# A change to a kernel

A Trainium2 kernel in raw Bass. Each change is traced through the code before it is run; then its result is given, and at the end why.

## The inputs

From the reference program:

~~~python
kernel_name = 'mk_gnn_preln_d2_gnn_r8_d529f2'
~~~

The reference program's inputs, by name, type and shape:

~~~text
x: float32 [6250, 512]
src: int32 [100000]
dst: int32 [100000]
L0_gnn_W: float32 [8, 512, 64]
L0_gnn_att_w: float32 [8, 128]
L1_gnn_norm1_g: float32 [512]
L1_gnn_norm1_b: float32 [512]
L1_gnn_norm2_g: float32 [512]
L1_gnn_norm2_b: float32 [512]
L1_gnn_W_conv: float32 [512, 512]
L1_gnn_b_conv: float32 [512]
L1_gnn_Wq: float32 [512, 512]
L1_gnn_Wk: float32 [512, 512]
L1_gnn_Wv: float32 [512, 512]
L1_gnn_Wo: float32 [512, 512]
L1_gnn_proj: float32 [256, 64]
~~~

## The kernel

This version passes the check below. Parts that the changes do not touch are left out, as marked.

~~~python
from contextlib import ExitStack
import concourse.bass as bass
from concourse import mybir
P = 128
F32 = mybir.dt.float32
BF16 = mybir.dt.bfloat16
I32 = mybir.dt.int32
I16 = mybir.dt.int16
ALU = mybir.AluOpType
ACT = mybir.ActivationFunctionType
AX_X = mybir.AxisListType.X
N = 6250
E = 100000
D = 512
KD = D // P
H, O = 8, 64
TILES = (N + P - 1) // P
LAST = N - (TILES - 1) * P
HO = O + 1
ACC_W = H * HO
ROW_W = ACC_W + H
# ... lines 22 to 25 left out
COLS = 1024
# ... lines 27 to 40 left out
AD_W = 14 * D
assert EDGE_ROWS * EDGE_COLS == E and 2 * PAD_COLS >= LOT - 1 and 2 * TILES <= P and P * COLS == 1 << ALL_BITS
SB = COLS // P
LOTS = SB // 2
ROWS = -(-(E + TILES * (LOT - 1)) // COLS)
# ... lines 46 to 48 left out
CH = 2 * SB
# ... lines 50 to 53 left out
MAXN = 256
NT = MAXN // P
M = 256
MT = M // P
DH = 64
# ... lines 59 to 61 left out
        self.sem, self.names, self.n = sem, list(names), 0
        self.at = {name: i + 1 for i, name in enumerate(self.names)}
        assert len(self.at) == len(self.names)
    def done(self, instruction, name):
        assert self.names[self.n] == name, (self.names[self.n], name)
        self.n += 1
        instruction.then_inc(self.sem, 1)
    def wait(self, engine, name):
        engine.wait_ge(self.sem, self.at[name])
def build(nc, x, src, dst, W0, att_w, norm1_g, norm1_b, norm2_g, norm2_b, W_conv, b_conv, Wq, Wk, Wv, Wo, proj, out):
    with ExitStack() as ctx:
# ... lines 73 to 76 left out
        def sem(name):
            return ctx.enter_context(nc.semaphore(name))
        v, s, g, pet = nc.vector, nc.scalar, nc.gpsimd, nc.tensor
# ... lines 80 to 83 left out
        x1_table = nc.dram_tensor("x1_table", (TILES * P, D), F32).ap()
        h1_table = nc.dram_tensor("h1_table", (TILES * P, D), F32).ap()
        acc = sb("acc", [P, TILES, ACC_W], F32)
        big = sb("big", [P, BIG_W], F32)
        minorA = sb("minorA", [P, SB, P], I16)
        minorB = sb("minorB", [P, SB, P], I16)
        nodeB = sb("nodeB", [P, SB, P], BF16)
        tables = sb("tables", [P, 2, LOTS, P], I32)
        tileA = tables[0:1, 0, :, :].rearrange("p a r -> p (a r)").rearrange("p (r a) -> p r a", a=LOTS)
        onehot = sb("onehot", [P, 2, SB, P], F32)
        onehotT0 = sb("onehotT0", [P, COLS], BF16)
        nodes_all = sb("nodes_all", [P, 2, COLS], BF16)
        tileB = tables[0:1, 1, :, :].rearrange("p a r -> p (a r)").bitcast(I16).rearrange("p (r b) -> p r b", b=SB)
        withinB = onehot[:, 1, :, :].rearrange("p b n -> p (b n)")
        tile_of_chunk = tables[0:1, :, :, :].rearrange("p n a r -> p (n a r)").rearrange("p (r b) -> p r b", b=SB)
        def load_tiles(engine, table, row, first=0):
# ... lines 100 to 109 left out
        ones = sb("ones", [P, H], F32)
# ... lines 111 to 130 left out
        small = sb("small", [P, 96], F32)
        def part_of(at, width):
            return big[:, at:at + width]
        rows_flat = part_of(0, SB * D)
        rows2_flat = part_of(SB * D, SB // 2 * D)
        ad_flat = part_of(SB * D + SB // 2 * D, AD_W)
        keys_flat = part_of(SB * D + SB // 2 * D + AD_W, 2 * COLS)
        wk_flat = part_of(SB * D + SB // 2 * D + AD_W + 2 * COLS, 2 * COLS)
        rows = rows_flat.rearrange("p (a b) -> p a b", b=D)
        rows2 = rows2_flat.rearrange("p (a b) -> p a b", b=D)
        keys = keys_flat.rearrange("p (a c) -> p a c", c=COLS)
        wk = wk_flat.rearrange("p (a c) -> p a c", c=COLS)
# ... lines 143 to 146 left out
        acc_flat = acc[:, :, :].rearrange("p t w -> p (t w)")
        look_flat = look_space[:, :]
        look = look_flat[:, 0:TILES * 3 * H].rearrange("p (t n h) -> p t n h", t=TILES, n=3)
        oh_flat = onehot[:, :, :, :].rearrange("p a b c -> p (a b c)")
# ... lines 151 to 170 left out
        psA = pb("psA", [P, COLS], F32)
        psB = pb("psB", [P, COLS], F32)
        psCD = pb("psCD", [P, 3 * 512], F32)
        psC, psD = psCD[:, 0:COLS], psCD[:, COLS:3 * 512]
        psE = pb("psE", [P, 512], F32)
# ... lines 176 to 206 left out
        for flat, at in spaces.values():
# ... lines 208 to 237 left out
        nodes_spread = sem("nodes_spread")
        acc_zeroed = sem("acc_zeroed")
# ... lines 240 to 246 stand in the diff
            def __init__(self, name, bufs, ps, copied, own_stages):
                self.bufs, self.ps, self.copied = bufs, ps, copied
                self.step, self.turned = sem("sort_step" + name), sem("turned" + name)
# ... lines 250 to 298 left out
        lot_added = sem("lot_added")
        ADD_CREDIT = 2
# ... lines 301 to 317 left out
        def wait_count(engine, signal, value):
            if not isinstance(value, int) or value > 0:
                engine.wait_ge(signal, value)
        x_in = [sem(f"x_in{q}") for q in range(4)]
        x_last = sem("x_last")
        zeroed = sem("zeroed")
# ... lines 324 to 334 stand in the diff
        h1_blocked = sem("h1_blocked")
# ... lines 336 to 343 stand in the diff
            return psB[:, k * (P + 1):(k + 1) * (P + 1)] if k < KD - 1 else psB[:, D:D + P + 1]
        GROUPS = [(0, 2), (2, 8), (8, 16), (16, 24), (24, 32), (32, 40), (40, 45), (45, TILES)]
# ... lines 346 to 353 stand in the diff
        bnst = moment_space[:, 0:6 * TILES].rearrange("p (t c) -> p t c", c=6)
        mean1, var1, dif1 = (moment_space[:, 320 + 64 * n:320 + 64 * n + TILES] for n in range(3))
        def load_nodes(sp, r, q):
            sp.dma_start(nodes_all[:, q, :], slot_nodes[r, :].broadcast_to([P, COLS])).then_inc(row_loaded[q], 16)
        def load_masks(sp, b):
            sp.dma_start(breaks[:, b.k, 0:P], mask_table[bass.ds(b(P, 0), P), :]).then_inc(masks_in[b.k], 16)
            sp.dma_start(chunk_marks[0:H, b.k, :, :], chunk_table[:, bass.ds(b(CH, 0), CH)].unsqueeze(0)
                         .broadcast_to([H, 2, CH])).then_inc(masks_in[b.k], 16)
        def layer0_sync(sp):
# ... lines 363 to 383 left out
                next_nodes(batch(BATCHES - 1), q)
            for q in range(2):
# ... lines 386 to 391 stand in the diff
            sp.wait_ge(zeroed, 1)
# ... lines 393 to 416 stand in the diff
            def gather_batch(b, under_sort=False):
                for q in range(2):
# ... lines 419 to 421 left out
                    for a in range(LOTS):
                        pool.wait_ge(lot_ps, b(LB, q * LOTS + a + 1))
# ... lines 424 to 435 left out
            def scale_sums(t):
                row = head_cols[:, bass.ds(t, 1), :, 0:O].rearrange("p a h o -> p (a h) o")
# ... lines 438 to 500 left out
        def layer0_vector(dve, link, links):
# ... lines 502 to 558 left out
            def rescale(b, tile):
                dve.wait_ge(lot_added, b(LB, ADD_CREDIT))
                row = head_cols[:, bass.ds(tile, 1), :, :].rearrange("p a h w -> p (a h) w")
# ... lines 562 to 710 left out
            pass_batch(batch(BATCHES - 1), None)
            layer1_tensor(pe)
# ... lines 713 to 722 stand in the diff
        ones_mat = maxd_flat[:, 0:P]
        ones_heads = iota_pad[:, 0:P]
        look_f32 = look_flat.bitcast(F32)
        hT = rows2_flat[:, 2 * D:2 * D + KD * MAXN].rearrange("p (k n) -> p k n", k=KD)
        qT = nodes_all[:, :, :].rearrange("p q c -> p (q c)").bitcast(F32).rearrange("p (j n) -> p j n", j=KD)
        kT = oh_flat[:, 0:KD * MAXN].rearrange("p (j n) -> p j n", j=KD)
        q_squares = oh_flat[:, 1024:1024 + KD * MAXN]
# ... lines 730 to 738 stand in the diff
        hA = look_f32[:, 0:NT * D].rearrange("p (t d) -> p t d", t=NT)
        hattn = hA
# ... lines 741 to 747 left out
        kmd = stat[:, 2, 8:16]
        zden = stat[:, 2, 16:20]
        Wqkv_loaded = sem("Wqkv_loaded")
        proj_loaded = sem("proj_loaded")
        Wo_loaded = sem("Wo_loaded")
        Wc_loaded = sem("Wc_loaded")
        vec_loaded = sem("vec_loaded")
# ... lines 755 to 791 stand in the diff
        assert RING1 == 4
        class Row:
# ... lines 794 to 805 left out
        CHUNKS1 = ROWS1 * SB
        BLOCKS1 = -(-CHUNKS1 // P)
        counts_ps, tile_cols = psC[:, 0:SB], psC[:, SB:SB + BLOCKS1]
        node_numbers = psC[:, D:D + P]
        countsT_ps = psC[:, 0:D].bitcast(BF16)
# ... lines 811 to 817 stand in the diff
        counted1 = sem("counted1")
        counts_kept = sem("counts_kept")
        deg_step = sem("deg_step")
        DEG_AT = {name: n + 1 for n, name in enumerate(["tile_row", "tile_cols", "tile_marks", "countsT_ps", "countsT",
# ... lines 822 to 873 left out
        tbuf = oh_flat[:, 0:4 * D].rearrange("p (q d) -> p q d", q=4)
        def w_by_block(w):
            return w.rearrange("(k p) d -> p k d", p=P)
# ... lines 877 to 886 stand in the diff
            SPE.wait(sp, "wo")
            for vector, place in ((norm2_g, g2c), (norm2_b, b2c)):
                sp.dma_start(place, vector.rearrange("(k p) -> p k", p=P), allow_slow_non_contiguous=True).then_inc(g2_loaded, 16)
            sp.wait_ge(lot1_added, ADD1_CREDIT + ROWS1 * SB)
            for q in range(2):
                sp.dma_start(h_in[:, q, :], h1_table[q * P:(q + 1) * P, :]).then_inc(hc_in[q], 16)
            def load_x1(t):
                sp.dma_start(x1_places[t % AHEAD], x1_table[t * P:(t + 1) * P, :]).then_inc(x1_in[t % AHEAD], 16)
# ... lines 895 to 901 left out
            sp.dma_start(h_in[:, 0, :], h1_table[(TILES - 1) * P:TILES * P, :]).then_inc(hc_in[0], 16)
# ... lines 903 to 909 left out
                if t + AHEAD < TILES:
                    load_x1(t + AHEAD)
# ... lines 912 to 932 stand in the diff
                        g.indirect_dma_start(rows_l1[SB * r.place + b], None, h1_table,
                                             bass.IndirectOffsetOnAxis(ap=idx[:, r.place, b:b + 1], axis=0)).then_inc(h_arrived[r.place][hf], 16)
# ... lines 935 to 965 left out
        def layer1_scalar(act, link, links, put_indices):
            done = SACT.done
            def make_h1(target, t):
                row = acc[:, t, 0:D]
                if len(target.shape) == 3:
                    row = row.rearrange("p (k c) -> p k c", k=KD)
                return s.activation(target, row, ACT.Relu, scale=stat[:, 3, t:t + 1], bias=stat[:, 1, t:t + 1])
            def deviations(n):
                first, end = GROUPS[n]
# ... lines 975 to 990 stand in the diff
            def exp_k(h):
                SDVE.wait(act, "bk")
                for t in range(NT):
                    ins = s.activation(uk[:, h, t, :], uk[:, h, t, :], ACT.Exp, bias=bias_k[:, 2 * h + t:2 * h + t + 1])
                done(ins, f"ek{h}")
            def exp_q(h):
                SDVE.wait(act, f"bq{h}")
                if h >= 2:
                    SPE.wait(act, f"qfT{h - 2}")
# ... lines 1000 to 1004 left out
            for t in range(NT):
                act.wait_ge(rstd1_ready, 1)
                make_h1(hA[:, t, :], t).then_inc(hA_ready, 1)
            for t in range(NT):
# ... lines 1009 to 1068 stand in the diff
                for u in range(2):
                    act.wait_ge(h_arrived[r.place][u], r.turn(64, 64))
# ... lines 1071 to 1073 left out
                s.copy(counts[:, bass.ds(r(SB, 0), SB)], counts_ps).then_inc(counts_kept, 1)
            act.sem_inc(counts_kept, 1)
            each_row(act, 0, next_indices)
            act.wait_ge(deg_step, DEG_AT["countsT_ps"])
# ... lines 1078 to 1105 left out
        def layer1_vector(dve, link, links):
            done = SDVE.done
            def make_x1(t, xt):
                row = acc[:, t, 0:D].rearrange("p (h o) -> p h o", h=H)
# ... lines 1110 to 1115 left out
            def group_variance(n):
                first, end = GROUPS[n]
# ... lines 1118 to 1128 left out
            def group_rstd(n):
                first, end = GROUPS[n]
# ... lines 1131 to 1134 left out
            at_slot = [0]
            def x1_slots(n):
                for t in range(at_slot[0], at_slot[0] + n):
                    if t < TILES - 1:
                        dve.wait_ge(x_in[t % 4], 16 * (t // 4 + 1))
                        make_x1(t, xin[:, t % 4, :])
                    if t == TILES - 1:
                        dve.wait_ge(x_last, 16)
                        make_x1(t, xlast)
                    if 0 < t <= TILES:
                        row_moments(t - 1)
                    for g_n, (first, end) in enumerate(GROUPS):
                        if t == end:
                            group_variance(g_n)
                        if t == end + (g_n > 0):
                            group_rstd(g_n)
                at_slot[0] += n
# ... lines 1152 to 1154 left out
            def max_q(h):
                SPE.wait(dve, f"uq{h}")
# ... lines 1157 to 1159 left out
                SDVE.wait(dve, f"mq{h}")
                done(v.scalar_tensor_tensor(bias_q[:, 2 * h:2 * h + 2], m, -1.0, dg[:, 2 * h:2 * h + 2],
                                            ALU.mult, ALU.subtract), f"bq{h}")
            def shift_k(h):
                SACT.wait(dve, f"ek{h}")
# ... lines 1165 to 1212 stand in the diff
                ins.then_inc(bn1_step, 1)
                if wait:
                    dve.wait_ge(bn1_step, k[0])
            for h in hs:
                if h < H - 1:
# ... lines 1218 to 1225 stand in the diff
                done(v.tensor_scalar(z, av[:, :, DH], KEPS, None, ALU.add), f"zd{h}")
                SDVE.wait(dve, f"zd{h}")
                done(v.reciprocal(z, z), f"zr{h}")
                SDVE.wait(dve, f"zr{h}")
# ... lines 1230 to 1236 stand in the diff
                    step(v.tensor_tensor(squares_on_diagonal[:, KD - 1, :], gram_ps(KD - 1)[:, 0:P], ident, ALU.mult), False)
# ... lines 1238 to 1260 stand in the diff
                                nodeB[:, :, bass.ds(r(1, 0), 1)].broadcast_to([P, SB, P]),
                                ALU.is_equal).then_inc(onehot1_ready, 1)
            SPE.wait(dve, "aT")
            make_onehot(Row(None, 0))
# ... lines 1265 to 1282 stand in the diff
                    if b % 4 == 0:
                        tiles = load_tiles(dve, tile_of_chunk, r(1, 0), b)
# ... lines 1285 to 1365 left out
            finish(TILES - 1, 0)
        def layer1_tensor(pe):
# ... lines 1368 to 1376 stand in the diff
                j, o = h // 2, DH * (h % 2)
                for t in range(NT):
                    ins = pet.matmul(psA[:, h % 2 * 512 + t * M:h % 2 * 512 + (t + 1) * M], tT[o:o + DH, j, t * P:(t + 1) * P],
                                     projT[o:o + DH, :], start=True, stop=True)
                done(ins, f"{name}{h}")
            def sum_kv(h):
                SDVE.wait(pe, f"kf{h}")
                if h >= 1:
                    SDVE.wait(pe, f"kv{h - 1}")
                for mt in range(MT):
                    c = h % 2 * 256 + mt * (DH + 1)
                    for t in range(NT):
                        ins = pet.matmul(psD[:, c:c + DH + 1], uk[:, h, t, mt * P:(mt + 1) * P], values[:, t, h, :],
                                         start=(t == 0), stop=(t == NT - 1))
                done(ins, f"kv{h}")
            pe.wait_ge(hA_ready, NT)
            for k in range(KD):
                for t in range(NT):
                    ins = pet.transpose(psC[:, k * MAXN + t * P:k * MAXN + (t + 1) * P], hA[:, t, k * P:(k + 1) * P], ident)
            done(ins, "hT")
            for t in range(NT):
# ... lines 1398 to 1409 stand in the diff
                done(ins, f"v{t}")
            SACT.wait(pe, "qT")
            pe.wait_ge(proj_loaded, 32)
# ... lines 1413 to 1418 stand in the diff
                    for t in range(NT):
                        c = 512 + n * 16 + 4 * j + t
                        at = j * MAXN + t * P
# ... lines 1422 to 1454 stand in the diff
                    SACT.wait(pe, f"qfT{h - 2}")
                for mt in range(MT):
                    for t in range(NT):
# ... lines 1458 to 1478 stand in the diff
                    turn_q(h + 1)
            SDVE.wait(pe, f"at{H - 1}")
            SACT.wait(pe, f"eq{H - 1}")
            for k in range(KD):
# ... lines 1483 to 1493 stand in the diff
            ins.then_inc(deg_step, 1)
            SACT.wait(pe, "aT")
# ... lines 1496 to 1501 left out
            SACT.wait(pe, "wo")
# ... lines 1503 to 1621 left out
            def link(ins):
                links[0] += 1
                ins.then_inc(act_link, 1)
                act.wait_ge(act_link, links[0])
# ... lines 1626 to 1705 left out
            def link(ins):
                links[0] += 1
                ins.then_inc(dve_link, 1)
                dve.wait_ge(dve_link, links[0])
# ... lines 1710 to 2040 left out
~~~

## The check

Each version is built for the chip and then run in the instruction-level simulator with its race detector on. The run must end, and the outputs must be finite and agree with the reference within bounds. A version can fail by a data race, a semaphore race, a deadlock, NaN or inf, wrong values, a read of memory that it has not written, or a refusal by the build. The simulator fills memory that was never written with NaN and refuses most reads of bytes that still belong to an earlier tile.

## Change 1, to the kernel above

~~~diff
--- before.py
+++ after.py
@@ -240,7 +240,6 @@
         sortB_done = sem("sortB_done")
         hold = sem("hold")
         look_ready = sem("look_ready")
-        done = sem("done")
         DENSE_PAIRS = TILES // 2
         CROSSINGS = 2 * (ALL_BITS - ROW_BITS)
         class Sort:
@@ -324,11 +323,17 @@
         normed = sem("normed")
         moments = sem("moments")
         x1_ready = sem("x1_ready")
-        x1_stored = sem("x1_stored")
+        x1_stored = [sem(f"x1_stored{n}") for n in range(2)]
+        CLEARED = (0, 30, TILES)
+        LAST_CLEAR = 40
+        SUMMED = tuple(range(17, 46, 3))
+        h1_summed = sem("h1_summed")
+        def products(t):
+            return t - sum(u < t for u in SUMMED)
         var1_ready = sem("var1_ready")
         rstd1_ready = sem("rstd1_ready")
         h1_ready = sem("h1_ready")
-        h1_stored = [sem(f"h1_stored{q}") for q in range(4)]
+        h1_stored = [sem(f"h1_stored{q}") for q in range(6)]
         den_ready = sem("den_ready")
         x_scaled = sem("x_scaled")
         hA_ready = sem("hA_ready")
@@ -336,8 +341,10 @@
         ones_set = sem("ones_set")
         grams = sem("grams")
         xin = rows[:, 0:4, :]
-        xlast = ad_flat[:, 12 * D:13 * D]
-        hout = ad_flat[:, 0:4 * D].rearrange("p (q d) -> p q d", q=4)
+        xlast = ad_flat[:, 13 * D:14 * D]
+        hout = [ad_flat[:, n * D:(n + 1) * D] for n in range(4)] + [minorA[:, :, :].rearrange("p b r -> p (b r)").bitcast(F32),
+                                                                    onehotT0[:, :].bitcast(F32)]
+        KEPT = len(hout)
         BLOCKED = 3
         h1_blocks = rows_flat[:, 4 * D:4 * D + BLOCKED * KD * (P + 1)].rearrange("p (q k c) -> p q k c", q=BLOCKED, k=KD)
         def gram_ps(k):
@@ -346,8 +353,7 @@
         def group_of(t):
             return next(n for n, (first, end) in enumerate(GROUPS) if first <= t < end)
         def h1_store_slot(t):
-            first, end = GROUPS[group_of(t)]
-            return min(TILES - 1, end + 3 + (3 * (t - first) + 3) // 4)
+            return (8, 9, 15, 17, 20, 22, 25, 27)[t] if t < 8 else min(TILES - 1, 28 + t)
         QUADS = TILES // 4
         assert TILES == 4 * QUADS + 1
         moment_space = alphas[:, :, :].rearrange("p t c -> p (t c)")[:, P:]
@@ -386,6 +392,9 @@
                 sp.wait_ge(row_loaded[q], 16 * (BATCHES + 1))
             for k in range(2):
                 sp.wait_ge(masks_in[k], 32 * ((BATCHES + 1 - k) // 2))
+            sp.wait_ge(lot_added, ADD_CREDIT + (ROWS - 2) * LOTS)
+            for w, place in ((Wq, Wq_s), (Wk, Wk_s), (Wv, Wv_s)):
+                sp.dma_start(place, w_by_block(w)).then_inc(Wqkv_loaded, 16)
             sp.wait_ge(lot_added, ADD_CREDIT + ROWS * LOTS)
             for q in range(4):
                 sp.dma_start(xin[:, q, :], x[q * P:(q + 1) * P, :]).then_inc(x_in[q], 16)
@@ -393,24 +402,24 @@
             sp.dma_start(xlast[0:LAST, :], x[(TILES - 1) * P:N, :]).then_inc(x_last, 16)
             def store_h1(t):
                 sp.wait_ge(h1_ready, t + 1)
-                sp.dma_start(h1_table[t * P:(t + 1) * P, :], hout[:, t % 4, :]).then_inc(h1_stored[t % 4], 16)
-            for w, place in ((Wq, Wq_s), (Wk, Wk_s), (Wv, Wv_s)):
-                sp.dma_start(place, w_by_block(w)).then_inc(Wqkv_loaded, 16)
+                sp.dma_start(h1_table[t * P:(t + 1) * P, :], hout[t % KEPT]).then_inc(h1_stored[t % KEPT], 16)
+            for u in range(2):
+                sp.dma_start(proj_s[:, :, u, :], proj.rearrange("(t p) d -> p t d", p=P)).then_inc(proj_loaded, 16)
             for t in range(TILES):
                 sp.wait_ge(x1_ready, t + 1)
-                sp.dma_start(x1_table[t * P:(t + 1) * P, :], acc[:, t, 0:D]).then_inc(x1_stored, 16)
+                sp.dma_start(x1_table[t * P:(t + 1) * P, :], acc[:, t, 0:D]).then_inc(
+                    x1_stored[sum(t >= end for end in CLEARED[1:])], 16)
                 if t + 4 < TILES - 1:
                     sp.dma_start(xin[:, t % 4, :], x[(t + 4) * P:(t + 5) * P, :]).then_inc(x_in[t % 4], 16)
                 for u in range(TILES):
                     if h1_store_slot(u) == t:
                         store_h1(u)
-                if t in (2, 4):
-                    sp.dma_start(proj_s[:, :, t // 4, :], proj.rearrange("(t p) d -> p t d", p=P)).then_inc(proj_loaded, 16)
-                if t == 18:
+                if t == 30:
+                    SPE.wait(sp, "v1")
                     sp.dma_start(Wo_s, w_by_block(Wo)).then_inc(Wo_loaded, 16)
                 if t == 24:
                     sp.dma_start(g1c, norm1_g.rearrange("(k p) -> p k", p=P), allow_slow_non_contiguous=True).then_inc(vec_loaded, 16)
-                if t == 30:
+                if t == 28:
                     sp.dma_start(b1c, norm1_b.rearrange("(k p) -> p k", p=P), allow_slow_non_contiguous=True).then_inc(vec_loaded, 16)
             layer1_sync(sp)
         def layer0_gpsimd(pool):
@@ -713,10 +722,11 @@
         def blocks(flat_view):
             return flat_view.rearrange("p (k d) -> p k d", k=KD)
         Wc_s = blocks(ad_flat[:, 0:KD * D])
-        Wq_s = blocks(ad_flat[:, 4 * D:8 * D])
-        Wk_s = blocks(ad_flat[:, 8 * D:12 * D])
-        Wv_s = blocks(wk[:, :, :].rearrange("p a c -> p (a c)"))
-        Wo_s = blocks(keys[:, :, :].rearrange("p a c -> p (a c)"))
+        SPARE = CH * ROW_W - (SB + SB // 2) * D
+        Wq_s = blocks(ad_flat[:, SPARE:SPARE + 4 * D])
+        Wk_s = blocks(ad_flat[:, SPARE + 4 * D:SPARE + 8 * D])
+        Wv_s = Wo_s = blocks(keys[:, :, :].rearrange("p a c -> p (a c)"))
+        assert SPARE + 8 * D <= 13 * D
         proj_s = rows2_flat[:, 0:2 * MT * DH].rearrange("p (t u d) -> p t u d", t=MT, u=2)
         projT = pad_keys[:, :].bitcast(F32)
         maxd_flat = maxd[:, :, :].rearrange("p t h -> p (t h)")
@@ -730,9 +740,8 @@
         values = wk_flat[:, 0:NT * H * (DH + 1)].rearrange("p (t h d) -> p t h d", t=NT, h=H)
         uk = ad_flat[:, 4 * D:12 * D].rearrange("p (h t m) -> p h t m", h=H, t=NT)
         qfT = rows2_flat[:, 2 * D:2 * D + 2 * MT * MAXN].rearrange("p (q t n) -> p q t n", q=2, t=MT)
-        kvs = minorA[:, :, :].rearrange("p b r -> p (b r)").bitcast(F32)[:, 0:2 * MT * (DH + 1)].rearrange(
-            "p (q t d) -> p q t d", q=2, t=MT)
-        select_last = look_f32[:, NT * D:NT * D + P]
+        kvs = look_f32[:, 0:H * MT * (DH + 1)].rearrange("p (h t d) -> p h t d", h=H, t=MT)
+        select_last = look_f32[:, H * MT * (DH + 1):H * MT * (DH + 1) + P]
         attnT = oh_flat[:, 1024:1024 + KD * MAXN].rearrange("p (k n) -> p k n", k=KD)
         qf = oh_flat[:, 1024:2048].rearrange("p (q t m) -> p q t m", q=2, t=NT)
         attn = oh_flat[:, 0:NT * D].rearrange("p (t d) -> p t d", t=NT)
@@ -755,37 +764,36 @@
         bc_loaded = sem("bc_loaded")
         hs = range(H)
         SPE = Steps(sem("att_pe"), ["hT", "qT", "kT", "v0", "v1", "projT", "diag"] + [f"uk{h}" for h in hs] +
-                    ["uq0", "uq1", "kmT", "kmB", "kv0", "qfT0"] +
-                    [n for h in hs for n in ([f"uq{h + 2}"] if h < H - 2 else []) +
-                     ([f"kv{h + 1}"] if h < H - 1 else []) + [f"at{h}"] +
+                    ["uq0", "uq1", "kmT", "kmB"] + [f"kv{h}" for h in hs] + ["columns", "qfT0"] +
+                    [n for h in hs for n in ([f"uq{h + 2}"] if h < H - 2 else []) + [f"at{h}"] +
                      ([f"qfT{h + 1}"] if h < H - 1 else [])] + ["aT", "wo", "last"])
         SACT = Steps(sem("att_act"), ["hT", "qT", "kT", "projT", "sq"] + [f"uk{h}" for h in hs] + [f"ek{h}" for h in hs] +
                      ["eq0", "eq1"] + [n for h in hs for n in [f"qfT{h}"] + ([f"eq{h + 2}"] if h < H - 2 else [])] +
-                     ["aT", "wo"])
+                     ["aT", "list0", "list1", "list2", "wo"])
         SDVE = Steps(sem("att_dve"), ["ones", "v0", "v1", "diag", "sel", "ones_mat"] + [f"mk{h}" for h in hs] +
-                     ["km", "kmd", "bk", "mq0", "bq0", "mq1", "bq1"] + [f"kf{h}" for h in hs] + ["qf0", "kv0"] +
+                     ["km", "kmd", "bk", "mq0", "bq0", "mq1", "bq1"] + [f"kf{h}" for h in hs] + ["qf0"] + [f"kv{h}" for h in hs] + ["columns"] +
                      [n for h in hs for n in ([f"qf{h + 1}"] if h < H - 1 else []) +
-                      ([f"mq{h + 2}", f"bq{h + 2}"] if h < H - 2 else []) + ([f"kv{h + 1}"] if h < H - 1 else []) +
-                      [f"zd{h}", f"zr{h}", f"at{h}"]] + ["hat0", "hat1"])
+                      ([f"mq{h + 2}", f"bq{h + 2}"] if h < H - 2 else []) + [f"zd{h}", f"zr{h}", f"at{h}"]] + ["hat0", "hat1"])
         colsum = stat[:, 1, 0:8]
         vecs = alphas[:, :, :].rearrange("p t c -> p (t c)")
         g1c, b1c = vecs[:, 0:KD], vecs[:, 4:4 + KD]
         mean_c, var_c, scale_c, shift_c, sd_c = (vecs[:, 8 + 4 * n:12 + 4 * n] for n in range(5))
         shift_rows, bias_rows = (ad_flat[:, (4 + n) * D:(5 + n) * D] for n in range(2))
-        shift_wide = minorA[:, :, :].rearrange("p b r -> p (b r)").bitcast(F32).rearrange("p (k m) -> p k m", k=KD)
+        shift_wide = moment_space[:, 0:D].rearrange("p (k m) -> p k m", k=KD)
         y_ps = psB[:, :].rearrange("p (q d) -> p q d", q=2)
         bn1_sd = sem("bn1_sd")
         bn1_step = sem("bn1_step")
-        VAR_STEP = 9
+        VAR_STEP = 11
         squares_on_diagonal = moment_space[:, 0:D].rearrange("p (k c) -> p k c", k=KD)
         bn1_shift = sem("bn1_shift")
         bn1_ps = sem("bn1_ps")
-        acc_cleared = sem("acc_cleared")
-        tiles_listed = sem("tiles_listed")
+        column_sums = [oh_flat[:, n * D:(n + 1) * D] for n in range(2)]
+        square = wk_flat[:, NT * H * (DH + 1):NT * H * (DH + 1) + D]
+        columns, columns_kept = psE[:, 496:496 + 2 * KD], small[:, 80:80 + 2 * KD]
         rows_l1 = [place[:, D * n:D * (n + 1)] for place, count in (
-            (rows_flat, 8), (ad_flat[:, 6 * D:], 8), (rows2_flat, 4), (wk_flat, 4), (keys_flat, 4),
-            (nodes_all[:, :, :].rearrange("p q c -> p (q c)").bitcast(F32), 2),
-            (minorA[:, :, :].rearrange("p b r -> p (b r)").bitcast(F32), 1), (onehotT0[:, :].bitcast(F32), 1))
+            (rows_flat, 8), (ad_flat[:, 6 * D:], 8), (wk_flat, 4), (rows2_flat, 2),
+            (minorA[:, :, :].rearrange("p b r -> p (b r)").bitcast(F32), 1), (onehotT0[:, :].bitcast(F32), 1),
+            (rows2_flat[:, 2 * D:], 2), (nodes_all[:, :, :].rearrange("p q c -> p (q c)").bitcast(F32), 2), (keys_flat, 4))
             for n in range(count)]
         RING1 = len(rows_l1) // SB
         CYCLE = 3 * RING1
@@ -811,7 +819,7 @@
         deg_ps = psC[:, D - P // 2:D - P // 2 + TILES]
         counts = vecs[:, 256:].bitcast(BF16)[:, 0:CHUNKS1]
         countsT = ad_flat[:, 8 * D:9 * D].bitcast(BF16)
-        tile_row = counts[0:1, :]
+        tile_row = tables[0:1, 0, :, :].rearrange("p a r -> p (a r)").bitcast(BF16)[:, 0:CHUNKS1]
         tile_marks = maxd_flat[:, P:].bitcast(BF16)[:, 0:BLOCKS1 * TILES].rearrange("p (k t) -> p k t", t=TILES)
         def count_blocks():
             return [(k, min(P, CHUNKS1 - k * P)) for k in range(BLOCKS1)]
@@ -877,10 +885,11 @@
         def row_of(vector):
             return vector.rearrange("(u c) -> u c", u=1)
         def wait_h1_stored(engine):
-            for q in range(4):
-                engine.wait_ge(h1_stored[q], 16 * (QUADS + (q == 0)))
+            for q in range(KEPT):
+                engine.wait_ge(h1_stored[q], 16 * len(range(q, TILES, KEPT)))
         def layer1_sync(sp):
             wait_h1_stored(sp)
+            sp.wait_ge(h1_summed, 3 * len(SUMMED) + 2)
             sp.dma_start(Wc_s, w_by_block(W_conv)).then_inc(Wc_loaded, 16)
             SPE.wait(sp, f"kv{H - 1}")
             sp.dma_start(bias_rows, row_of(b_conv).broadcast_to([P, D])).then_inc(bc_loaded, 16)
@@ -912,21 +921,29 @@
             for q in range(4):
                 sp.wait_ge(out_stored[q], 16 * (QUADS + (q == 0)))
         def layer1_gpsimd(pool):
-            pool.wait_ge(x1_stored, 16 * TILES)
-            for first, end in ((0, 28), (28, 40), (40, TILES)):
-                pool.wait_ge(h1_blocked, end)
-                g.memset(acc_flat[:, first * ACC_W:end * ACC_W], 0.0).then_inc(acc_cleared, 1)
+            SPE.wait(pool, f"uk{H - 1}")
+            for total in column_sums:
+                g.memset(total, 0.0).then_inc(h1_summed, 1)
+            for n, t in enumerate(SUMMED):
+                row = hout[t % KEPT]
+                pool.wait_ge(h1_ready, t + 1)
+                pool.wait_ge(h1_summed, 3 * n + 2)
+                g.tensor_tensor(square, row, row, ALU.mult).then_inc(h1_summed, 1)
+                g.tensor_tensor(column_sums[0], column_sums[0], row, ALU.add).then_inc(h1_summed, 1)
+                pool.wait_ge(h1_summed, 3 * n + 4)
+                g.tensor_tensor(column_sums[1], column_sums[1], square, ALU.add).then_inc(h1_summed, 1)
             wait_h1_stored(pool)
-            pool.wait_ge(grams, TILES)
+            pool.wait_ge(grams, products(TILES))
             pool.sem_inc(hold, 1)
             def gather_row(r):
                 pool.wait_ge(idx3, r(1, 1))
                 if r.i is None and r.c == 1:
+                    SPE.wait(pool, f"kv{H - 1}")
+                if r.i is None and r.c == 3:
                     SPE.wait(pool, f"at{H - 1}")
-                if r.i is None and r.c == 3:
-                    SPE.wait(pool, "wo")
-                    pool.wait_ge(bn1_ps, 1)
                 for hf in range(2):
+                    if r.i is None and r.c == 3 and hf == 1:
+                        SPE.wait(pool, "wo")
                     pool.wait_ge(lot1_ps, r(SB, 4 * hf + 4))
                     pool.sem_inc(hold, 1)
                     for b in range(4 * hf, 4 * hf + 4):
@@ -975,16 +992,21 @@
                 act.wait_ge(moments, n + 1)
                 s.activation(stat[:, 2, first:end], var1[:, first:end], ACT.Sqrt, bias=small[:, 0:1]).then_inc(var1_ready, 1)
             def h1_tile(t):
-                q = t % 4
+                q = t % KEPT
                 act.wait_ge(rstd1_ready, group_of(t) + 1)
-                if t >= 4:
-                    act.wait_ge(h1_stored[q], 16 * (t // 4))
-                make_h1(hout[:, q, :], t).then_inc(h1_ready, 1)
+                if t >= KEPT:
+                    act.wait_ge(h1_stored[q], 16 * (t // KEPT))
+                if t - KEPT in SUMMED:
+                    act.wait_ge(h1_summed, 3 * SUMMED.index(t - KEPT) + 5)
+                make_h1(hout[q], t).then_inc(h1_ready, 1)
+                if t in SUMMED:
+                    return
                 if t == 0:
                     act.wait_ge(ones_set, 1)
-                if t >= BLOCKED:
-                    act.wait_ge(grams, t - BLOCKED + 1)
-                make_h1(h1_blocks[:, t % BLOCKED, :, 0:P], t).then_inc(h1_blocked, 1)
+                n = products(t)
+                if n >= BLOCKED:
+                    act.wait_ge(grams, n - BLOCKED + 1)
+                make_h1(h1_blocks[:, n % BLOCKED, :, 0:P], t).then_inc(h1_blocked, 1)
             def keep_uk(h):
                 SPE.wait(act, f"uk{h}")
                 done(s.copy(uk[:, h, :, :].rearrange("p t m -> p (t m)"), psA[:, h % 2 * 512:h % 2 * 512 + 512]), f"uk{h}")
@@ -1009,60 +1031,63 @@
                 h1_tile(t)
             SPE.wait(act, "hT")
             done(s.copy(hT.rearrange("p k n -> p (k n)"), psC[:, :]), "hT")
+            deviations(1)
+            h1_tile(2)
+            h1_tile(3)
             SPE.wait(act, "qT")
             done(s.mul(qT.rearrange("p k n -> p (k n)"), psA[:, :], SCALE), "qT")
+            h1_tile(4)
+            deviations(2)
+            h1_tile(5)
             SPE.wait(act, "kT")
             done(s.mul(kT.rearrange("p k n -> p (k n)"), psC[:, :], SCALE), "kT")
-            deviations(1)
+            h1_tile(6)
+            h1_tile(7)
+            deviations(3)
             SPE.wait(act, "projT")
             done(s.copy(projT, psA[:, 0:M]), "projT")
             SACT.wait(act, "kT")
             s.activation(q_squares, qT.rearrange("p j n -> p (j n)"), ACT.Square)
             done(s.activation(k_squares, kT.rearrange("p j n -> p (j n)"), ACT.Square), "sq")
-            for t in range(2, 8):
-                h1_tile(t)
-            for h in range(4):
+            h1_tile(8)
+            deviations(4)
+            for h in hs:
                 keep_uk(h)
-            deviations(2)
-            for h in range(4, H):
-                h1_tile(h + 4)
-                keep_uk(h)
-            for t in range(12, 16):
-                h1_tile(t)
-            deviations(3)
-            for t in range(16, 24):
-                h1_tile(t)
-            deviations(4)
+                h1_tile(9 + h)
+                if h == 5:
+                    deviations(5)
+            deviations(6)
+            h1_tile(17)
+            deviations(7)
             for a in range(4):
-                h1_tile(24 + a)
+                h1_tile(18 + a)
                 exp_k(2 * a)
                 exp_k(2 * a + 1)
             exp_q(0)
             exp_q(1)
-            for t in range(28, 32):
+            for t in range(22, 36):
                 h1_tile(t)
-            for n in range(5, len(GROUPS)):
-                deviations(n)
-                for t in range(*GROUPS[n]):
-                    h1_tile(t)
             for c in range(RING1):
                 put_indices(minorB, c, c, idx3)
+            s.copy(tile_row, tileB.rearrange("p r b -> p (r b)")[:, 0:CHUNKS1]).then_inc(deg_step, 1)
+            for t in range(36, TILES):
+                h1_tile(t)
             for h in hs:
                 SPE.wait(act, f"qfT{h}")
                 done(s.copy(qfT[:, h % 2, :, :].rearrange("p t n -> p (t n)"), psC[:, h % 2 * 512:h % 2 * 512 + 512]), f"qfT{h}")
                 if h < H - 2:
                     exp_q(h + 2)
-                if h == H - 3:
+                if h == 2:
                     act.wait_ge(bn1_step, VAR_STEP)
                     s.activation(sd_c, var_c, ACT.Sqrt, bias=small[:, 0:1]).then_inc(bn1_sd, 1)
-                    s.copy(tile_row, tileB.rearrange("p r b -> p (r b)")[:, 0:CHUNKS1]).then_inc(deg_step, 1)
             SPE.wait(act, "aT")
             done(s.copy(attnT.rearrange("p k n -> p (k n)"), psA[:, :]), "aT")
-            act.wait_ge(deg_step, DEG_AT["tile_row"])
+            act.wait_ge(deg_step, DEG_AT["tile_cols"])
             for n, (first, end) in enumerate(((0, LOTS * P // SB), (LOTS * P // SB, 3 * LOTS * P // (2 * SB)),
                                               (3 * LOTS * P // (2 * SB), ROWS1))):
-                s.copy(tile_of_chunk[:, first:end, :], tileB[:, first:end, :]).then_inc(tiles_listed, 1)
-                act.wait_ge(tiles_listed, n + 1)
+                if n:
+                    SACT.wait(act, f"list{n - 1}")
+                done(s.copy(tile_of_chunk[:, first:end, :], tileB[:, first:end, :]), f"list{n}")
             SPE.wait(act, "wo")
             done(s.copy(hattn.rearrange("p t d -> p (t d)"), psA[:, :]), "wo")
             def next_indices(r):
@@ -1165,48 +1190,60 @@
                 done(v.tensor_scalar(uk[:, h, :, :], uk[:, h, :, :], M ** -0.5, KEPS, ALU.mult, ALU.add), f"kf{h}")
             def keep_kv(h):
                 SPE.wait(dve, f"kv{h}")
-                if h >= 2:
-                    SPE.wait(dve, f"at{h - 2}")
-                done(v.tensor_copy(kvs[:, h % 2, :, :], psD[:, h % 2 * 256:h % 2 * 256 + MT * (DH + 1)]
+                done(v.tensor_copy(kvs[:, h, :, :], psD[:, h % 2 * 256:h % 2 * 256 + MT * (DH + 1)]
                                    .rearrange("p (t d) -> p t d", t=MT)), f"kv{h}")
             def shift_q(h):
                 SACT.wait(dve, f"eq{h}")
                 done(v.tensor_scalar(qf[:, h % 2, :, :], qf[:, h % 2, :, :], M ** -0.5, KEPS, ALU.mult, ALU.add), f"qf{h}")
-            x1_slots(16)
+            def x1_upto(slot):
+                x1_slots(slot - at_slot[0])
+            def clear(first, end):
+                dve.wait_ge(h1_ready, end)
+                dve.wait_ge(h1_blocked, products(end))
+                link(v.memset(acc_flat[:, first * ACC_W:end * ACC_W], 0.0))
+            x1_upto(26)
             SPE.wait(dve, "v1")
             done(v.memset(values, 1.0), "ones")
             SDVE.wait(dve, "ones")
             for t, ps in enumerate((psD, psE)):
                 done(v.tensor_copy(values[:, t, :, 0:DH], ps[:, :].rearrange("p (h d) -> p h d", h=H)), f"v{t}")
-            x1_slots(1)
+            x1_upto(34)
             SPE.wait(dve, "diag")
             done(v.tensor_copy(dg, psC[:, 512:544]), "diag")
             done(v.tensor_copy(select_last, ident[:, P - 1:P].broadcast_to([P, P])), "sel")
             done(v.memset(ones_heads, 1.0), "ones_mat")
-            x1_slots(2)
             for h in hs:
+                x1_upto(36 + h)
                 max_k(h)
-                x1_slots(1)
-            x1_slots(2)
+            x1_upto(46)
             SPE.wait(dve, "kmT")
             done(v.tensor_reduce(km8[0:H, :], psC[0:H, 0:P], AX_X, ALU.max), "km")
             SDVE.wait(dve, "km")
             done(v.tensor_scalar(kmd[0:H, :], ident[0:H, 0:H], km8[0:H, :], None, ALU.mult), "kmd")
-            x1_slots(2)
+            x1_upto(47)
             SPE.wait(dve, "kmB")
             done(v.scalar_tensor_tensor(bias_k.rearrange("p (h t) -> p h t", t=NT),
                                         psC[:, 512:512 + H].unsqueeze(2).broadcast_to([P, H, NT]), -1.0,
                                         dg[:, 16:32].rearrange("p (h t) -> p h t", t=NT), ALU.mult, ALU.subtract), "bk")
             max_q(0)
-            x1_slots(1)
             max_q(1)
-            x1_slots(8)
+            x1_upto(TILES + 2)
+            dve.wait_ge(x1_stored[0], 16 * CLEARED[1])
+            clear(0, 8)
             for h in hs:
                 shift_k(h)
-                x1_slots(1)
             shift_q(0)
-            x1_slots(TILES + 2 - at_slot[0])
+            clear(8, 18)
             keep_kv(0)
+            keep_kv(1)
+            clear(18, CLEARED[1])
+            for h in range(2, H - 1):
+                keep_kv(h)
+            dve.wait_ge(x1_stored[1], 16 * (TILES - CLEARED[1]))
+            clear(CLEARED[1], LAST_CLEAR)
+            keep_kv(H - 1)
+            SPE.wait(dve, "columns")
+            done(v.tensor_copy(columns_kept, columns), "columns")
             k = [0]
             def step(ins, wait=True):
                 k[0] += 1
@@ -1218,8 +1255,6 @@
                     shift_q(h + 1)
                 if h < H - 2:
                     max_q(h + 2)
-                if h < H - 1:
-                    keep_kv(h + 1)
                 SPE.wait(dve, f"at{h}")
                 av = psE[:, h % 2 * 256:h % 2 * 256 + NT * (DH + 1)].rearrange("p (t d) -> p t d", t=NT)
                 z = zden[:, 2 * (h % 2):2 * (h % 2) + 2]
@@ -1230,7 +1265,7 @@
                 done(v.tensor_tensor(attn[:, :, h * DH:(h + 1) * DH], av[:, :, 0:DH],
                                      z.unsqueeze(2).broadcast_to([P, NT, DH]), ALU.mult), f"at{h}")
                 if h == 0:
-                    dve.wait_ge(grams, TILES)
+                    dve.wait_ge(grams, products(TILES))
                     step(v.tensor_tensor(squares_on_diagonal[:, 0:KD - 1, :],
                                          psB[:, 0:(KD - 1) * (P + 1)].rearrange("p (k c) -> p k c", c=P + 1)[:, :, 0:P],
                                          ident.unsqueeze(1).broadcast_to([P, KD - 1, P]), ALU.mult), False)
@@ -1238,23 +1273,27 @@
                     step(v.tensor_copy(colsum[:, 0:KD - 1],
                                        psB[:, 0:(KD - 1) * (P + 1)].rearrange("p (k c) -> p k c", c=P + 1)[:, :, P]), False)
                     step(v.tensor_copy(colsum[:, KD - 1:KD], gram_ps(KD - 1)[:, P:P + 1]))
+                    step(v.tensor_tensor(colsum[:, 0:KD], colsum[:, 0:KD], columns_kept[:, 0:KD], ALU.add), False)
                 if h == 1:
                     step(v.tensor_reduce(colsum[:, KD:2 * KD], squares_on_diagonal, AX_X, ALU.add))
+                    step(v.tensor_tensor(colsum[:, KD:2 * KD], colsum[:, KD:2 * KD], columns_kept[:, KD:2 * KD], ALU.add))
                     dve.wait_ge(vec_loaded, 32)
                     step(v.tensor_scalar(mean_c, colsum[:, 0:KD], 1.0 / N, None, ALU.mult))
                     step(v.tensor_scalar(var_c, colsum[:, KD:2 * KD], 1.0 / N, None, ALU.mult))
                     step(v.tensor_tensor(shift_c, mean_c, mean_c, ALU.mult))
                     step(v.tensor_tensor(var_c, var_c, shift_c, ALU.subtract))
                     assert k[0] == VAR_STEP
-                if h == H - 2:
+                if h == 3:
                     dve.wait_ge(bn1_sd, 1)
                     step(v.reciprocal(sd_c, sd_c))
                     step(v.tensor_tensor(scale_c, g1c, sd_c, ALU.mult))
                     step(v.tensor_tensor(shift_c, mean_c, scale_c, ALU.mult))
                     step(v.tensor_tensor(shift_c, b1c, shift_c, ALU.subtract))
-            v.memset(ones_mat, 1.0).then_inc(bn1_step, 1)
-            k[0] += 1
-            v.tensor_copy(shift_wide, shift_c.unsqueeze(2).broadcast_to([P, KD, P])).then_inc(bn1_shift, 1)
+                    v.tensor_copy(shift_wide, shift_c.unsqueeze(2).broadcast_to([P, KD, P])).then_inc(bn1_shift, 1)
+                if h == H - 2:
+                    dve.wait_ge(bn1_ps, 1)
+                    step(v.tensor_copy(shift_rows, psD))
+            step(v.memset(ones_mat, 1.0), False)
             link(v.tensor_copy(node_numbers, iota_row[:, :]))
             def make_onehot(r):
                 v.tensor_tensor(onehot[:, r.q, :, :], node_numbers.unsqueeze(1).broadcast_to([P, SB, P]),
@@ -1265,18 +1304,15 @@
             dve.wait_ge(deg_step, DEG_AT["tile_cols"])
             v.tensor_tensor(tile_marks, iota_row[:, 0:TILES].unsqueeze(1).broadcast_to([P, BLOCKS1, TILES]),
                             tile_cols.unsqueeze(2).broadcast_to([P, BLOCKS1, TILES]), ALU.is_equal).then_inc(deg_step, 1)
-            dve.wait_ge(bn1_ps, 1)
-            step(v.tensor_copy(shift_rows, psD))
             dve.sem_inc(lot1_added, ADD1_CREDIT - 1)
             for kk in range(KD):
-                step(v.tensor_scalar(Wc_s[:, kk, :], Wc_s[:, kk, :], scale_c[:, kk:kk + 1], None, ALU.mult), kk == KD - 1)
+                step(v.tensor_scalar(Wc_s[:, kk, :], Wc_s[:, kk, :], scale_c[:, kk:kk + 1], None, ALU.mult), False)
+            step(v.memset(acc_flat[:, LAST_CLEAR * ACC_W:], 0.0))
             SACT.wait(dve, "wo")
             SPE.wait(dve, "last")
             for t in range(NT):
                 done(v.tensor_tensor(hattn[:, t, :], hattn[:, t, :], psE[:, :], ALU.subtract), f"hat{t}")
             SDVE.wait(dve, f"hat{NT - 1}")
-            dve.wait_ge(acc_cleared, 3)
-            dve.wait_ge(tiles_listed, 3)
             dve.sem_inc(lot1_added, 1)
             def add_row(r):
                 for b in range(SB):
@@ -1368,9 +1404,12 @@
             done = SPE.done
             pe.sem_inc(lot1_ps, LOT1_CREDIT)
             def gram(t):
-                pe.wait_ge(h1_blocked, t + 1)
+                if t in SUMMED:
+                    return
+                n = products(t)
+                pe.wait_ge(h1_blocked, n + 1)
                 for k in range(KD):
-                    ins = pet.matmul(gram_ps(k), h1_blocks[:, t % BLOCKED, k, 0:P], h1_blocks[:, t % BLOCKED, k, :],
+                    ins = pet.matmul(gram_ps(k), h1_blocks[:, n % BLOCKED, k, 0:P], h1_blocks[:, n % BLOCKED, k, :],
                                      start=(t == 0 and k in (0, KD - 1)), stop=(t == TILES - 1 and k >= KD - 2))
                 ins.then_inc(grams, 1)
             def features(tT, h, name):
@@ -1398,12 +1437,14 @@
                 gram(t)
             SACT.wait(pe, "hT")
             pe.wait_ge(Wqkv_loaded, 48)
-            for w, ps, name in ((Wq_s, psA, "qT"), (Wk_s, psC, "kT")):
+            for w, ps, name, first in ((Wq_s, psA, "qT", 2), (Wk_s, psC, "kT", 4)):
                 for j in range(KD):
                     for k in range(KD):
                         ins = pet.matmul(ps[:, j * MAXN:(j + 1) * MAXN], w[:, k, j * P:(j + 1) * P], hT[:, k, :],
                                          start=(k == 0), stop=(k == KD - 1))
                 done(ins, name)
+                for t in (first, first + 1):
+                    gram(t)
             for t, ps in enumerate((psD, psE)):
                 for k in range(KD):
                     ins = pet.matmul(ps[:, :], hT[:, k, t * P:(t + 1) * P], Wv_s[:, k, :], start=(k == 0), stop=(k == KD - 1))
@@ -1413,6 +1454,8 @@
             for t in range(MT):
                 ins = pet.transpose(psA[:, t * P:(t + 1) * P], proj_s[:, t, :, :].rearrange("p u d -> p (u d)"), ident)
             done(ins, "projT")
+            gram(6)
+            gram(7)
             SACT.wait(pe, "sq")
             for n in range(2):
                 for j in range(KD):
@@ -1422,33 +1465,32 @@
                         ins = pet.matmul(psC[:, c:c + 3:2], (q_squares, k_squares)[n][:, at:at + P], half[:, :],
                                          start=True, stop=True)
             done(ins, "diag")
-            for t in range(2, 5):
-                gram(t)
             features(kT, 0, "uk")
             features(kT, 1, "uk")
-            for t in range(5, 8):
-                gram(t)
+            gram(8)
+            gram(9)
             for h in range(2, H):
                 SACT.wait(pe, f"uk{h - 2}")
                 features(kT, h, "uk")
-                if h >= 4:
-                    gram(h + 4)
-            gram(12)
+                gram(8 + h)
             SACT.wait(pe, "uk6")
             features(qT, 0, "uq")
             SACT.wait(pe, "uk7")
             features(qT, 1, "uq")
-            for t in range(13, 18):
-                gram(t)
+            gram(16)
             SDVE.wait(pe, f"mk{H - 1}")
             done(pet.transpose(psC[0:H, 0:P], mxk, ident), "kmT")
-            for t in range(18, 21):
-                gram(t)
+            gram(17)
             SDVE.wait(pe, "kmd")
             done(pet.matmul(psC[:, 512:512 + H], ones_heads[0:H, :], kmd[0:H, :], start=True, stop=True), "kmB")
-            for t in range(21, TILES):
+            for t in range(18, 28):
                 gram(t)
-            sum_kv(0)
+            for h in hs:
+                gram(28 + 2 * h)
+                gram(29 + 2 * h)
+                sum_kv(h)
+            for t in range(28 + 2 * H, TILES):
+                gram(t)
             def turn_q(h):
                 SDVE.wait(pe, f"qf{h}")
                 if h >= 2:
@@ -1458,21 +1500,30 @@
                         c = h % 2 * 512 + mt * MAXN + t * P
                         ins = pet.transpose(psC[:, c:c + P], qf[:, h % 2, t, mt * P:(mt + 1) * P], ident)
                 done(ins, f"qfT{h}")
+            pe.wait_ge(h1_summed, 3 * len(SUMMED) + 2)
+            for n, total in enumerate(column_sums):
+                for k in range(KD):
+                    ins = pet.matmul(columns[:, n * KD + k:n * KD + k + 1], total[:, k * P:(k + 1) * P], ones[:, 0:1],
+                                     start=True, stop=True)
+            done(ins, "columns")
             turn_q(0)
             for h in hs:
                 if h < H - 2:
                     SACT.wait(pe, f"eq{h}")
                     features(qT, h + 2, "uq")
-                if h < H - 1:
-                    sum_kv(h + 1)
+                if h == H - 3:
+                    pe.wait_ge(bn1_shift, 1)
+                    pe.wait_ge(Wc_loaded, 16)
+                    for k in range(KD):
+                        ins = pet.matmul(psD, shift_wide[:, k, :], Wc_s[:, k, :], start=(k == 0), stop=(k == KD - 1))
+                    ins.then_inc(bn1_ps, 1)
                 SACT.wait(pe, f"qfT{h}")
                 SDVE.wait(pe, f"kv{h}")
-                if h >= 1:
-                    SDVE.wait(pe, f"at{h - 1}")
+                SDVE.wait(pe, f"at{h - 1}" if h else "columns")
                 for t in range(NT):
                     c = h % 2 * 256 + t * (DH + 1)
                     for mt in range(MT):
-                        ins = pet.matmul(psE[:, c:c + DH + 1], qfT[:, h % 2, mt, t * P:(t + 1) * P], kvs[:, h % 2, mt, :],
+                        ins = pet.matmul(psE[:, c:c + DH + 1], qfT[:, h % 2, mt, t * P:(t + 1) * P], kvs[:, h, mt, :],
                                          start=(mt == 0), stop=(mt == MT - 1))
                 done(ins, f"at{h}")
                 if h < H - 1:
@@ -1483,11 +1534,6 @@
                 for t in range(NT):
                     ins = pet.transpose(psA[:, k * MAXN + t * P:k * MAXN + (t + 1) * P], attn[:, t, k * P:(k + 1) * P], ident)
             done(ins, "aT")
-            pe.wait_ge(bn1_shift, 1)
-            pe.wait_ge(Wc_loaded, 16)
-            for k in range(KD):
-                ins = pet.matmul(psD, shift_wide[:, k, :], Wc_s[:, k, :], start=(k == 0), stop=(k == KD - 1))
-            ins.then_inc(bn1_ps, 1)
             pe.wait_ge(deg_step, DEG_AT["tile_row"])
             for k, n in count_blocks():
                 ins = pet.matmul(tile_cols[0:n, k:k + 1], tile_row[:, k * P:k * P + n], one_b[0:1, :], start=True, stop=True)
~~~

### Trace

1. Hunks in order.
- `done` goes; `x1_stored` becomes 2 semaphores, `h1_stored` 6, and `h1_summed` is new.
- `hout` has six slots (`minorA` and `onehotT0` join); `xlast` moves to 13D. The store slots change.
- SP loads Wq/Wk/Wv two rows before layer 0 ends; Wo waits for `v1`.
- `Wq_s`, `Wk_s` start at SPARE; `Wv_s` and `Wo_s` share `keys`. `kvs` moves to `look_f32`, `select_last` shifts within it, and `shift_wide` moves to `moment_space`.
- Step lists, `VAR_STEP`, `rows_l1` order and `tile_row` change.
- Pool sums ten h1 tiles instead of clearing `acc`. ACT, DVE and PE are reordered; DVE clears `acc`; PE adds `columns` in psE and makes the shift product earlier.

2. Space. CH=16 and ROW_W=8*65+8=528, so SPARE=8448-6144=2304. Wq is 2304..4352, Wk 4352..6400, `xlast` 6656..7168, `hout` 0..2048: disjoint. `minorA` is 1024 int16 = 512 fp32, and `onehotT0` is 1024 bf16 = 512 fp32. `uk` (2048..6144) overlays Wq/Wk, but ACT writes it after SPE `uk0`, behind the qT and kT products. `kvs` takes 8*2*65=1040 columns and `select_last` 1040..1168. `look_space`'s width is left out; `look` alone needs 49*24=1176 elements. `hA` below them is read by the `hT` transposes, before any kv product.

3. Does the early weight load hit live layer-0 data? It waits for `ADD_CREDIT + (ROWS - 2) * LOTS`. The ring's first half of 16 chunks ends exactly at SPARE; its second half covers `Wq_s`, `Wk_s` and `keys`, and that wait shows its last batch added. Other layer-0 uses of `ad_flat` are left out.

4. Are the new `hout` slots safe? Tile 6 reuses slot 0 after `h1_stored[0]>=16`; tile 14 uses slot 2 after 32, i.e. stores 2 and 8. SUMMED is 17,20,...,44. Tile 23 also waits for `h1_summed>=5`, which is two memsets plus three operations. Tile 47 waits for 29, which covers tile 41. Tile 44 has no successor in slot 2, and Wc, loaded over it, waits for 32. Each slot's stores are serialized, so a partial count cannot satisfy a wait.

5. Does the store schedule deadlock? Stores 0..7 sit at slots 8,9,15,17,20,22,25,27, later ones at 28+t, capped at slot 48. DVE runs 26 slots before it needs `v1`. SP at slot 20 needs tile 4, which follows `qT`; Wq was loaded beforehand. `deviations(3)` needs slot 24, whose x is loaded at slot 20. `deviations(4)` needs slot 32, reached in `x1_upto(34)` after `v1`; x 32 is loaded at slot 28, after store 7. Wo's wait at slot 30 needs PE's `v1`, which needs ACT's tiles only up to 5 and so DVE's slot 16. Tile 14 needs store 8 at slot 36, so `x1_upto(37)` after `max_k(0)`, while ACT is at h=5. `deviations(5)` needs slot 40, after `mk4`. `deviations(6)` needs slot 45, after `mk7`; x 45 is loaded at slot 41 and the stores up to 13 are possible. `deviations(7)` needs slot 49 after `max_q(1)`; PE reaches `uq1` and `kmB` with gram 16 only. No cycle appears.

6. Gram numbering. `products(17)=17`, `products(18)=17`, `products(49)=39`. ACT and PE both index with `products(t)` and both skip SUMMED. ACT's tile 22 has n=20 and waits for 18 grams, reachable after `kmB`. Tiles 0 and 48 are unsummed, so start and stop flags still occur.

7. Pool sums. Memsets give 2. For n=0 the square and first add give 4; the wait for 4 precedes the add that reads `square`; it ends at 5. For n=9 the end is 32, which PE awaits as 3*10+2. `column_sums` overlay `kT`; `SPE.wait(pool, "uk7")` puts PE's reads before. DVE writes `attn` there only after SPE `columns`. All operands are SBUF.

8. Psum and `columns`. They occupy psE 496..503; `at0` waits for SDVE `columns`, so neither its start flag nor its write meets DVE's copy. Each column is one complete product. DVE's later `zd0` wait on the same semaphore covers `columns_kept`. Some lines that use other columns of `small` are left out.

9. Step lists. SPE: kv0..kv7, columns, qfT0, then uq/at/qfT. The PE code issues that. SDVE: qf0, kv0..kv7, columns; DVE does `shift_q(0)`, the kvs, `columns`. SACT: aT, list0..2, wo matches. Two added steps make 9 into 11.

10. Clearing. `clear(0,8)` waits for x stores 0..29 (480), `h1_ready` 8 and `h1_blocked` 8. `clear(18,30)` needs blocked 25; PE at kv1 has run gram 31. `clear(30,40)` precedes `keep_kv(7)`; PE needs only kv6 for its product and runs gram 42 first, so ACT moves on. The last memset follows `grams>=39`, hence blocked tile 48, and ACT's completions are in order.

11. BN shift. ACT takes sd at h=2 after step 11, DVE makes `shift_wide` at h=3, PE multiplies at h=5, DVE reads psD at h=6. Each wait points backwards. `counts` overlaps `moment_space`, but ACT writes it after `wo`, behind `bn1_ps`.

12. `tile_row` lies in tables[0], under `tile_of_chunk`. ACT waits for `tile_cols` (2) before the first list copy, so PE's reads are over. The copies write columns 0..511, 512..767, then onward, each behind the previous one. DVE's `wo` wait includes list2.

13. Gather ring. Row 1 (`ad_flat` from 6D) waits for kv7; row 2 uses `wk_flat`, two rows2 slots, `minorA`, `onehotT0`; row 3 waits for at7, then `wo` before `keys`. `square` is `wk_flat` 1040..1551, inside row 2. Can the gather overwrite it before Pool's last add reads it? No pool wait for 32 is printed. The read precedes the gather in Pool's FIFO, and waits for all stores, 39 grams and kv7 plus sixteen gathers stand between. The Trainium skill warns that a Q7 core may start the next Pool instruction while others finish, so this is thin. Descriptor generation by Pool comes after the add in its queue, and the long chain separates them in any simulated run.

14. The trace finds no certain fault. The riskiest access is row 2's gather over `square`; it rests on Pool queue order, through `wait_h1_stored(pool)` and `SPE.wait(pool, f"kv{H - 1}")`, not on a direct completion wait. If that is judged insufficient, the failure would be a data race. The forecast is a pass, with that reservation.

Verdict before the run: it passes the check (chance of passing: 64 in 100).

### Result

The version failed with a data race.

~~~text
RaceCondition: Single-core race (core 0)
WRITE(big) without proper synchronization with prior op READ(big) which is Pool instruction #977, but this WRITE is only synchronized with Pool instructions through #976. The current op is SDMA packets on SWDGE queue 0 (qPoolDynamic) engines 0,1,2,3,4,5,6,7,8,9,10,11,12,13,14,15 (#898 on engine 0).
Prior Instruction I-1160 :  PL TensorTensor wait:S[h1_summed]>=31 out=[dt.float32@onehot_set+512:[[2048, 128], [1, 512]]] in=[dt.float32@onehot_set+512:[[2048, 128], [1, 512]], dt.float32@big_set+16400:[[17408, 128], [1, 512]]] op=AluOpType.add  update:S[h1_summed]++1
Current Instruction I-1239 :  PL DMACopy out=[dt.float32@big_set+16384:[[17408, 128], [1, 512]]] in=[dt.float32@h1_table_set:[[512, 6272], [1, 512]], dt.int32@idx_set+18:[[32, 128], [1, 1]], R[Pool_last_index_1237]] queue=qPoolDynamic mode=Copy oob_is_err=True cce_op=AluOpType.bypass single_packet=False ant_dge_precooked=False  update:S[h_arrived20]+=16
~~~

## Trying a fix

Step 13 found this: Pool #977, waiting for `h1_summed` 31, is the last add, reading `square` at `big` 16400. Row 2's gather writes 16384..16895, synchronized only through #976. Queue order does not complete the add; Pool must wait for count 32 before gathering.

~~~diff
--- before.py
+++ after.py
@@ -935,4 +935,5 @@
             wait_h1_stored(pool)
             pool.wait_ge(grams, products(TILES))
+            pool.wait_ge(h1_summed, 3 * len(SUMMED) + 2)
             pool.sem_inc(hold, 1)
             def gather_row(r):
~~~

Two memsets and thirty operations give 32, so the new wait completes the last add before any gather writes `square`, `minorA` or `onehotT0`. All its increments precede it in Pool's own queue, so it adds no cycle and takes no space. PE and SP already wait for the same total. The remaining risk is a later fault that this race hid, in the reordered gather ring or the moved shift product. Chance of passing: 85 in 100.

The patched version passed the check.

The patched version passed, which confirms the missing wait; it was not run on a chip. The patch cures the fault: 32 includes the last add. Row 2 is the first row whose gathers reach `square`, so a wait at that row would also do. Placed before row 0, this one gives up any overlap of the last add with the gathers of rows 0 and 1. The column sums and the early shift product stay.

## Why change 1 failed

Queue order on Pool is not completion; what orders the gather is a wait that carries the reader's completion, directly or through another engine's step. The rule comes from the message and from the Trainium skill's GPSIMD page. None of Pool's own waits before row 2 carried that increment: the stores and the grams carry at most 29, through tile 47, and PE issues `kv7` before its own wait for 32. The index lists for the first four rows come before ACT's tile 36, so `idx3` carries less. What `lot1_ps` carries depends on `LOT1_CREDIT`, whose value is left out; the message shows that no wait, this one included, covered Pool #977. Before the change these columns needed no such wait, because Pool's only compute work there was the memsets of `acc`, which no gather overwrites.

On a chip, many waits and eighteen earlier gathers lie between, so actual damage is unlikely; not run.

The trace in hindsight. Step 13 named the exact pair and the missing wait for 32, then closed the question with "the long chain separates them in any simulated run". That assumed the race detector judges elapsed time, while it judges semaphore order. Checking what each wait carries would have settled it: stores reach 29, the grams follow ACT's tiles 47 and 48 and so carry the same 29, and `SPE.wait(pool, f"kv{H - 1}")` stands for a PE step issued before `columns`, where PE waits for 32.

Step 14 again rested on "Pool queue order", against the warning that step 13 itself cited. One count was loose: sixteen gathers precede row 2, but eighteen precede the reported one (rows 0 and 1, then two of row 2).

To carry over. When bytes read by an engine's instructions are later overwritten by a DMA issued from the same queue, check that an explicit drain of that engine stands between them or that some wait before the DMA carries the completion of the last reader, directly or through another engine's step that itself waited for it. Time and queue position between the two do not count as order.
